# A change to a kernel

A Trainium2 kernel in Tile for eight cores. Each change is traced through the code before it is run; then its result is given, and at the end why.

## The inputs

From the reference program:

~~~python
kernel_name = 'mk_decoder_preln_d1_seqx_r4_81d2ee'
~~~

The reference program's inputs, by name, type and shape, before any split over the cores:

~~~text
x: bfloat16 [4, 512, 512]
ctx_2048: bfloat16 [4, 512, 512]
L0_attn_q_w: bfloat16 [512, 512]
L0_attn_q_b: bfloat16 [512]
L0_attn_k_w: bfloat16 [512, 512]
L0_attn_k_b: bfloat16 [512]
L0_attn_v_w: bfloat16 [512, 512]
L0_attn_v_b: bfloat16 [512]
L0_attn_o_w: bfloat16 [512, 512]
L0_attn_o_b: bfloat16 [512]
L0_ffn_W_up: bfloat16 [512, 512]
L0_ffn_W_down: bfloat16 [512, 512]
L0_ffn_W_gate: bfloat16 [8, 512]
L0_ffn_W_expert: bfloat16 [512, 512]
~~~

## The kernel

This version passes the check below.

~~~python
import ml_dtypes
import numpy as np
import concourse.bass as bass
from concourse import mybir
from concourse.masks import make_identity
from concourse.kernels.custom_comms.operand import get_peer_info
from concourse.libnrt import ArmIdentity
from concourse.replica_groups import get_hbm_peer
BF = mybir.dt.bfloat16
F32 = mybir.dt.float32
AF = mybir.ActivationFunctionType
ALU = mybir.AluOpType
PAIR = ("core_a", "core_b")
SC = 32 ** -0.5
OWN0, OWN1, KA, KB = 0, 1, 2, 3
def input_shard_spec():
    rows = (("core_a", "core_b", "hbm"), None)
    return {"x": (PAIR, None, None), "ctx_2048": (PAIR, None, None),
            "L0_attn_o_w": rows, "L0_ffn_W_up": rows, "L0_ffn_W_down": rows}
def kernel(tc, ins, outs):
    nc = tc.nc
    x, cx, out = ins["x"], ins["ctx_2048"], outs[0]
    W = {k: ins["L0_attn_%s_w" % k] for k in "qkvo"}
    Bi = {k: ins["L0_attn_%s_b" % k] for k in "qkvo"}
    gtab = np.zeros((2, 128, 2), np.float32)
    gtab[0, :, 1] = 1.0
    gtab[1, :, 0] = 1.0
    gate_dram = nc.inline_tensor(gtab, name="gate_table")
    own = ((0, 3), (1, 2))
    ktab = np.zeros((2, 128, 2, 2, 512), np.float32)
    for h in range(2):
        for a, order in enumerate((own[h] + own[1 - h], (0, 1, 2, 3))):
            kpos = np.concatenate([np.arange(128) + 128 * t for t in order])
            for q in range(2):
                ktab[h, :, a, q] = kpos[None, :] <= 128 * own[h][q] + np.arange(128)[:, None]
    keep_dram = nc.inline_tensor(ktab.astype(ml_dtypes.bfloat16), name="keep_table")
    with (
        tc.sbuf_pool(name="sb", bufs=1) as sb,
        tc.sbuf_pool(name="wk", bufs=2) as wk,
        tc.psum_pool(name="ps", bufs=2) as ps,
    ):
        xin = sb.tile([128, 2, 512], BF, name="xin")
        cin = sb.tile([128, 4, 512], BF, name="cin")
        wn = {}
        for k in ("k", "q", "v", "ex"):
            wn[k] = sb.tile([128, 4, 512], BF, name="wn_" + k)
        wsh = sb.tile([64, 3, 512], BF, name="wsh")
        wshT = sb.tile([128, 3, 4, 64], BF, name="wshT")
        wall = sb.tile([128, 8, 3, 4, 64], BF, name="wall")
        wupT = sb.tile([128, 4, 512], BF, name="wupT")
        wg = sb.tile([8, 512], BF, name="wg")
        qb = sb.tile([128, 4], BF, name="qb")
        kb = sb.tile([128, 4], BF, name="kb")
        vb = sb.tile([128, 512], BF, name="vb")
        ob = sb.tile([1, 512], BF, name="ob")
        gates = sb.tile([128, 2], F32, name="gates")
        zero = sb.tile([128, 512], BF, name="zero")
        nc.vector.memset(zero[:], 0.0)
        ones = sb.tile([1, 128], BF, name="ones")
        nc.vector.memset(ones[:], 1.0)
        def wload(eng, k, src, n=1):
            v = src[:, :].rearrange("(g p) f -> p g f", p=128)
            s = 4 // n
            for i in range(n):
                eng.dma_start(out=wn[k][:, i * s:(i + 1) * s, :], in_=v[:, i * s:(i + 1) * s, :])
        pid0 = nc.sync.partition_id()
        hs = pid0 % 2
        offs = [hs * 128, 384 - hs * 128, 128 - hs * 128, 256 - hs * 256]
        wk_v = W["k"][:, :].rearrange("(g p) f -> p g f", p=128)
        nc.scalar.dma_start(out=wn["k"][:, 0:2, :], in_=wk_v[:, 0:2, :])
        for p in range(2):
            nc.sync.dma_start(out=xin[:, p, :], in_=x[0, bass.ds(offs[p], 128), :])
        nc.sync.dma_start(out=wn["k"][:, 2:4, :], in_=wk_v[:, 2:4, :])
        wload(nc.sync, "q", W["q"], 2)
        warm = sb.tile([1, 1], F32, name="warm")
        nc.scalar.activation(warm[:], zero[0:1, 0:1], AF.Exp)
        for i, w in enumerate((W["o"], ins["L0_ffn_W_up"], ins["L0_ffn_W_down"])):
            nc.sync.dma_start(out=wsh[:, i, :], in_=w[:, :])
        wload(nc.sync, "v", W["v"])
        nc.sync.dma_start(out=kb[:], in_=Bi["k"][:].rearrange("(g p) -> p g", p=128))
        nc.sync.dma_start(out=qb[:], in_=Bi["q"][:].rearrange("(g p) -> p g", p=128))
        nc.sync.dma_start(out=vb[:], in_=Bi["v"][:].partition_broadcast(128))
        nc.sync.dma_start(out=gates[:], in_=gate_dram[bass.ds(hs, 1), :, :].rearrange("a p c -> (a p) c"))
        nc.sync.dma_start(out=ob[:], in_=Bi["o"][:].rearrange("(a f) -> a f", a=1))
        nc.sync.dma_start(out=wg[:], in_=ins["L0_ffn_W_gate"][:, :])
        def mid_loads():
            nc.gpsimd.memset(cin[0:1, :, 0:1], 0.0)
            for p in range(4):
                nc.sync.dma_start(out=cin[:, p, :], in_=cx[0, bass.ds(offs[p], 128), :])
        def late_loads():
            nc.gpsimd.memset(wn["ex"][0:1, 0, 0:1], 0.0)
            wload(nc.sync, "ex", ins["L0_ffn_W_expert"])
        ident = sb.tile([128, 128], BF, name="ident")
        make_identity(nc, ident[:])
        mb = sb.tile([128, 2, 128], BF, name="mb")
        nc.gpsimd.memset(mb[:], 0.0)
        nc.gpsimd.affine_select(mb[:], mb[:], [[0, 2], [1, 128]], ALU.is_ge, -1e30, base=0, channel_multiplier=-1)
        mhalf = sb.tile([128, 2], F32, name="mhalf")
        nc.gpsimd.memset(mhalf[:], -0.5)
        vaug = sb.tile([128, 2, 16, 33], BF, name="vaug")
        vaugR = sb.tile([128, 2, 16, 33], BF, name="vaugR")
        caug = sb.tile([128, 4, 16, 33], BF, name="caug")
        nc.gpsimd.memset(vaug[:, :, :, 32:33], 1.0)
        nc.gpsimd.memset(caug[:, :, :, 32:33], 1.0)
        vbg = sb.tile([128, 2, 16, 33], BF, name="vbg")
        cag = sb.tile([128, 16, 33], BF, name="cag")
        cbg = sb.tile([128, 16, 33], BF, name="cbg")
        hv = nc.vector.partition_id() % 2
        qsel_off = 128 - hv * 128
        early = sb.tile([1, 1], BF, name="early")
        nc.vector.tensor_copy(early[:], zero[0:1, bass.ds(qsel_off, 1)])
        def stats(parts, st=None):
            mv = wk.tile([128, 2], F32, name="mv", bufs=4)
            if st is None:
                st = wk.tile([128, len(parts), 6], F32, name="st%d" % len(parts), bufs=4)
                for i, s in enumerate(parts):
                    nc.vector.bn_stats(out=st[:, i, :], in_=s)
            nc.vector.bn_aggr(out=mv[:], in_=st[:].rearrange("p a b -> p (a b)"))
            ve = wk.tile([128, 1], F32, name="ve", bufs=4)
            nc.vector.tensor_scalar(ve[:], mv[:, 1:2], 1e-5, None, ALU.add)
            rs = wk.tile([128, 1], F32, name="rs", bufs=4)
            nc.gpsimd.tensor_tensor(rs[:], ve[:], mhalf[:, 0:1], ALU.pow)
            return mv, rs
        def dummy(dst, n=1):
            for i in range(n):
                nc.tensor.matmul(dst, zero[:, 0:128], zero[:])
        def transpose4(dst, srcs, eng, tag="m", nd=0):
            t = ps.tile([128, 4, 128], BF, name=tag)
            for i, s in enumerate(srcs):
                nc.tensor.transpose(t[:, i, :], s, ident[:])
            if eng == "act":
                nc.scalar.copy(dst, t[:])
            else:
                nc.vector.tensor_copy(dst, t[:])
        def chunks(ap):
            return [ap[:, c * 128:(c + 1) * 128] for c in range(4)]
        wT = {k: sb.tile([128, 4, 512], BF, name="wT_" + k) for k in ("k", "q", "v")}
        WT = {k: wall[:, :, i].rearrange("p r c o -> p c r o") for i, k in enumerate(("o", "up", "dn"))}
        def wtrans(k, g, eng):
            transpose4(wT[k][:, :, g * 128:(g + 1) * 128], chunks(wn[k][:, g, :]), eng)
        def wtrans2(k, a, eng, tag):
            t = ps.tile([128, 2, 4, 128], BF, name=tag)
            for g in range(2):
                for c in range(4):
                    nc.tensor.transpose(t[:, g, c, :], wn[k][:, 2 * a + g, c * 128:(c + 1) * 128], ident[:])
            dst = wT[k][:].rearrange("p c (g o) -> p g c o", g=4)[:, 2 * a:2 * a + 2]
            if eng == "act":
                nc.scalar.copy(dst, t[:])
            else:
                nc.vector.tensor_copy(dst, t[:])
        def trans16(dst, src, engs):
            t = ps.tile([128, 4, 4, 128], BF, name="s")
            for g in range(4):
                for c in range(4):
                    nc.tensor.transpose(t[:, g, c, :], src[:, g, c * 128:(c + 1) * 128], ident[:])
            for a in range(2):
                d = dst.rearrange("p c (g o) -> p g c o", g=4)[:, 2 * a:2 * a + 2]
                if engs[a] == "act":
                    nc.scalar.copy(d, t[:, 2 * a:2 * a + 2])
                else:
                    nc.vector.tensor_copy(d, t[:, 2 * a:2 * a + 2])
        xT = sb.tile([128, 4, 256], BF, name="xT")
        KT = sb.tile([128, 4, 256], BF, name="KT")
        KTR = sb.tile([128, 4, 256], BF, name="KTR")
        KTB = sb.tile([128, 4, 128], BF, name="KTB")
        QT = sb.tile([128, 4, 256], BF, name="QT")
        QS = sb.tile([128, 4, 128], BF, name="QS")
        cT = sb.tile([128, 4, 512], BF, name="cT")
        x2T = sb.tile([128, 4, 256], BF, name="x2T")
        def four(blocks, gp, rp, diag, nd, sel=False, pre=None):
            s = ps.tile([128, 2, 512], F32, name="s")
            dummy(s[:, 0, :], nd)
            if pre:
                pre()
            sv = s[:].rearrange("p i (g t q) -> p i g t q", g=2, t=2)
            for i in range(2):
                if not sel:
                    nc.tensor.matmul(sv[:, i, :, diag, :], ident[:], mb[:], start=True, stop=True)
            for gi in range(2):
                g = 2 * gp + gi
                for t, (K, q) in enumerate(blocks):
                    for i in range(2):
                        rr = slice(32 * (2 * rp + i), 32 * (2 * rp + i) + 32)
                        nc.tensor.matmul(sv[:, i, gi, t, :], K(rr, g), q(rr, g), start=sel, stop=True, skip_group_check=not sel)
            pt = wk.tile([128, 4, 2, 128], BF, name="p1", bufs=8)
            nc.scalar.activation(pt[:], s[:].rearrange("p i (g t q) -> p (i g) t q", g=2, t=2), AF.Exp, scale=SC)
            return pt
        def blk(tile, p):
            return lambda rr, g: tile[rr, g, p * 128:p * 128 + 128]
        def s1(gp, rp, sel):
            return four(((blk(KT, 0), blk(QT, 0)), (blk(KTB, 0), blk(QS, 0))), gp, rp, 0, 0, sel)
        def s2(gp, rp, nd=0):
            return four(((blk(KT, 0), blk(QT, 1)), (blk(KT, 1), blk(QT, 1))), gp, rp, 1, nd, True)
        def s3(gp, rp, sel, nd=0):
            return four(((blk(cT, 0), blk(x2T, 0)), (blk(cT, KA), blk(x2T, 0))), gp, rp, 0, nd, sel)
        def s5(rp, nd=0):
            s = ps.tile([128, 2, 512], F32, name="s")
            dummy(s[:, 0, :], nd)
            for g in range(4):
                for i in range(2):
                    rr = slice(32 * (2 * rp + i), 32 * (2 * rp + i) + 32)
                    nc.tensor.matmul(s[:, i, g * 128:g * 128 + 128], KTR[rr, g, 0:128], QT[rr, g, 128:256])
            pt = wk.tile([128, 8, 128], BF, name="p5")
            nc.scalar.activation(pt[:], s[:].rearrange("p i (g q) -> p (i g) q", g=4), AF.Exp, scale=SC)
            return pt
        def s4(g, rp, sel, nd=0):
            s = ps.tile([128, 2, 512], F32, name="s")
            dummy(s[:, 0, :], nd)
            for i in range(2):
                if not sel:
                    nc.tensor.matmul(s[:, i, 128:256], ident[:], mb[:, 0, :], start=True, stop=True)
            for p in range(4):
                for i in range(2):
                    rr = slice(32 * (2 * rp + i), 32 * (2 * rp + i) + 32)
                    nc.tensor.matmul(s[:, i, p * 128:p * 128 + 128], cT[rr, g, p * 128:p * 128 + 128], x2T[rr, g, 128:256], start=sel, stop=True, skip_group_check=not sel)
            pt = wk.tile([128, 2, 4, 128], BF, name="p4", bufs=8)
            nc.scalar.activation(pt[:].rearrange("p i t q -> p i (t q)"), s[:], AF.Exp, scale=SC)
            if sel:
                nc.gpsimd.affine_select(pt[:, :, OWN1, :], pt[:, :, OWN1, :], [[0, 2], [1, 128]], ALU.is_ge, 0.0, base=0, channel_multiplier=-1)
            return pt
        rls = [sb.tile([128, 2, 16], F32, name="rls%d" % q) for q in range(2)]
        oks = sb.tile([128, 2, 2, 16], BF, name="oks")
        onescol = sb.tile([128, 1], BF, name="onescol")
        nc.vector.memset(onescol[:], 1.0)
        flags = [sb.tile([1, 1], mybir.dt.int32, name="flag%d" % q) for q in range(2)]
        def check_rows(q):
            ge = wk.tile([128, 2, 16], F32, name="ge")
            nc.gpsimd.tensor_scalar(ge[:], rls[q][:], 1e-20, None, ALU.is_ge)
            le = wk.tile([128, 2, 16], F32, name="le")
            nc.gpsimd.tensor_scalar(le[:], rls[q][:], 1e20, None, ALU.is_le)
            nc.gpsimd.tensor_tensor(oks[:, q], ge[:], le[:], ALU.mult)
        cnts = [None, None]
        def flag_mm(q):
            cnts[q] = ps.tile([1, (q + 1) * 32], F32, name="pv")
            nc.tensor.matmul(cnts[q][:], onescol[:], oks[:, 0:q + 1].rearrange("p q a h -> p (q a h)"))
        def set_flag(q):
            low = wk.tile([1, 1], F32, name="low")
            nc.vector.tensor_reduce(low[:], cnts[q][:], mybir.AxisListType.X, ALU.min)
            nc.vector.tensor_scalar(flags[q][:], low[:], 127.5, None, ALU.is_lt)
        def pv_mm(q, a, h0, nh, terms):
            acc = ps.tile([128, 512], F32, name="pv")
            av = acc[:, 0:nh * 33].rearrange("p (h d) -> p h d", d=33)
            for hi in range(nh):
                lst = terms(h0 + hi)
                for n, (l, rh) in enumerate(lst):
                    nc.tensor.matmul(av[:, hi, :], l, rh, start=n == 0, stop=n == len(lst) - 1)
            rl = rls[q][:, a, h0:h0 + nh].rearrange("p (h o) -> p h o", o=1)
            nc.vector.reciprocal(rl, av[:, :, 32:33])
            return av, rl
        def norm(dst, av, rl):
            nc.vector.tensor_tensor(dst.rearrange("p (h d) -> p h d", d=32), av[:, :, 0:32],
                                    rl.to_broadcast([128, rl.shape[1], 32]), ALU.mult)
        def t1of(p1, h):
            g, r = h // 4, h % 4
            return p1[g // 2, r // 2], (r % 2) * 2 + g % 2
        def terms_self(q, p1, p2, p5):
            def f(h):
                g, r = h // 4, h % 4
                t1, idx = t1of(p1, h)
                if q == 0:
                    lst = [(t1[:, idx, 0, :], vaug[:, OWN0, h, :])]
                else:
                    t2, _ = t1of(p2, h)
                    lst = [(t2[:, idx, p, :], vaug[:, p, h, :]) for p in (OWN0, OWN1)]
                    lst.append((p5[r // 2][:, (r % 2) * 4 + g, :], vaugR[:, 0, h, :]))
                lst.append((t1[:, idx, 1, :], vbg[:, q, h, :]))
                return lst
            return f
        def terms_x(q, p3, p4):
            def f(h):
                g, r = h // 4, h % 4
                if q == 0:
                    t, idx = t1of(p3, h)
                    return [(t[:, idx, 0, :], caug[:, OWN0, h, :]), (t[:, idx, 1, :], cag[:, h, :])]
                t = p4[g, r // 2]
                return ([(t[:, r % 2, p, :], caug[:, p, h, :]) for p in (OWN0, OWN1, KA)]
                        + [(t[:, r % 2, KB, :], cbg[:, h, :])])
            return f
        x2 = [sb.tile([128, 512], F32, name="x2_%d" % q) for q in range(2)]
        om = [None, None]
        ctT = [None, None]
        cts = [None, None]
        def self_pv(q, hf, tf):
            if hf == 0:
                cts[q] = wk.tile([128, 512], BF, name="ct")
            av, rl = pv_mm(q, 0, hf * 8, 8, tf)
            norm(cts[q][:, hf * 256:(hf + 1) * 256], av, rl)
        def self_pre(q, nd=0):
            om[q] = ps.tile([128, 512], F32, name="m")
            dummy(om[q][:], nd)
        def self_T(q):
            ctT[q] = wk.tile([128, 4, 128], BF, name="ctT")
            transpose4(ctT[q][:], chunks(cts[q][:]), "dve", "pv")
        def self_res(q):
            nc.tensor.matmul(om[q][:], ident[:], xin[:, q, :], start=True, stop=False)
            nc.tensor.matmul(om[q][:], ones[:], ob[:], start=False, stop=False)
        def self_o(q):
            m = om[q]
            for c in range(4):
                nc.tensor.matmul(m[:], ctT[q][:, c, :], WT["o"][:, c], start=False, stop=c == 3)
            om[q] = (m, *stats([m[:]]))
        def self_norm(q):
            m, mv, rs = om[q]
            xn = wk.tile([128, 512], BF, name="xn2")
            nc.vector.tensor_scalar(xn[:], m[:], mv[:, 0:1], rs[:], ALU.subtract, ALU.mult)
            nc.scalar.copy(x2[q][:], m[:])
            return xn
        def self_tail_b(q, xn):
            transpose4(x2T[:, :, q * 128:(q + 1) * 128], chunks(xn[:]), "dve", "pv")
        mine0 = sb.tile([128, 512], BF, name="mine0")
        mine1 = [sb.tile([128, 256], BF, name="mine1%d" % n) for n in range(2)]
        mines = [sb.tile([128, 512 if n == 0 else 256], BF, name="mines%d" % n) for n in range(3)]
        mine = [[mine0[:, 0:256], mine0[:, 256:512]], [m[:] for m in mine1]]
        every0 = sb.tile([128, 8, 512], BF, name="every0")
        every1 = [sb.tile([128, 8, 256], BF, name="every1%d" % n) for n in range(2)]
        x3s = [sb.tile([128, 512], F32, name="x3_%d" % q) for q in range(2)]
        wgT = sb.tile([128, 4, 8], BF, name="wgT")
        x3st = [sb.tile([128, 4, 6], F32, name="x3st_%d" % q) for q in range(2)]
        def x_pv(q, h0, nh, tf):
            sl = slice(h0 * 32, (h0 + nh) * 32)
            ca = wk.tile([128, nh * 32], F32, name="ca%d" % nh, bufs=4)
            av, rl = pv_mm(q, 1, h0, nh, tf)
            norm(ca[:], av, rl)
            nc.vector.tensor_tensor(x3s[q][:, sl], ca[:], x2[q][:, sl], ALU.add)
            for i in range(h0 // 4, (h0 + nh) // 4):
                nc.vector.bn_stats(out=x3st[q][:, i, :], in_=x3s[q][:, i * 128:(i + 1) * 128])
        def x_center(q):
            mv = wk.tile([128, 2], F32, name="mv", bufs=4)
            nc.vector.bn_aggr(out=mv[:], in_=x3st[q][:].rearrange("p a b -> p (a b)"))
            xc = wk.tile([128, 512], BF, name="xc")
            nc.vector.tensor_scalar(xc[:], x3s[q][:], mv[:, 0:1], None, ALU.subtract)
            ve = wk.tile([128, 1], F32, name="ve", bufs=4)
            nc.vector.tensor_scalar(ve[:], mv[:, 1:2], 1e-5, None, ALU.add)
            rs = wk.tile([128, 1], F32, name="rs", bufs=4)
            nc.gpsimd.tensor_tensor(rs[:], ve[:], mhalf[:, 0:1], ALU.pow)
            return xc, rs
        F = [{}, {}]
        def ffn_T(q, xc, rs, nd=0):
            f = F[q]
            f["rs"] = rs
            f["up"] = ps.tile([128, 4, 128], F32, name="m")
            dummy(f["up"][:].rearrange("p a b -> p (a b)"), nd)
            f["nT"] = wk.tile([128, 4, 128], BF, name="nT")
            transpose4(f["nT"][:], chunks(xc[:]), "dve", "pv")
        def ffn_lg(q):
            f, rs = F[q], F[q]["rs"]
            lg = ps.tile([128, 8], F32, name="pv")
            for c in range(4):
                nc.tensor.matmul(lg[:], f["nT"][:, c, :], wgT[:, c, :], start=c == 0, stop=c == 3)
            top = wk.tile([128, 8], F32, name="top")
            nc.vector.max(out=top[:], in_=lg[:])
            nm = wk.tile([128, 1], F32, name="nm")
            nc.vector.tensor_scalar(nm[:], top[:, 0:1], rs[:], -1.0, ALU.mult, ALU.mult)
            rw = wk.tile([128, 2], F32, name="rw")
            z = wk.tile([128, 1], F32, name="z")
            nc.scalar.activation(rw[:], top[:, 0:2], AF.Exp, bias=nm[:], scale=rs[:], accum_out=z[:])
            f["rw"], f["z"] = rw, z
        def ffn_lg2(q):
            f, rs, rw, z = F[q], F[q]["rs"], F[q]["rw"], F[q]["z"]
            rz = wk.tile([128, 1], F32, name="rz")
            nc.vector.reciprocal(rz[:], z[:])
            nc.vector.tensor_scalar(rz[:], rz[:], rs[:], None, ALU.mult)
            rn = wk.tile([128, 2], F32, name="rn")
            f["sw"] = wk.tile([128, 1], F32, name="sw")
            nc.vector.tensor_scalar(rn[:], rw[:], rz[:], 0.0, ALU.mult, ALU.add, accum_out=f["sw"][:])
        def ffn_up(q, o0, o1):
            f = F[q]
            for o in range(o0, o1):
                for c in range(4):
                    nc.tensor.matmul(f["up"][:, o, :], wupT[:, c, o * 128:(o + 1) * 128], f["nT"][:, c, :], start=c == 0, stop=c == 3)
            if o1 == 4:
                f["hT"] = wk.tile([128, 4, 128], BF, name="hT")
                nc.scalar.activation(f["hT"][:], f["up"][:], AF.Relu)
        def ffn_ex(q):
            f = F[q]
            ex = ps.tile([128, 512], F32, name="pv")
            for c in range(4):
                nc.tensor.matmul(ex[:], f["nT"][:, c, :], wn["ex"][:, c, :], start=c == 0, stop=c == 3)
            f["t1"] = wk.tile([128, 512], F32, name="t1")
            nc.vector.scalar_tensor_tensor(f["t1"][:], ex[:], f["sw"][:], x3s[q][:], ALU.mult, ALU.add)
        def ffn_dn(q, n):
            f = F[q]
            sl = slice(n * 256, (n + 1) * 256)
            f["dn", n] = dn = ps.tile([128, 256], F32, name="m")
            for c in range(4):
                nc.tensor.matmul(dn[:], f["hT"][:, c, :], WT["dn"][:, c, 4 * n:4 * n + 4], start=c == 0, stop=c == 3)
        def ffn_out(q, n, dst=None):
            f = F[q]
            sl = slice(n * 256, (n + 1) * 256)
            nc.vector.scalar_tensor_tensor(mine[q][n] if dst is None else dst, f["dn", n][:], f["rs"][:], f["t1"][:, sl], ALU.mult, ALU.add)
        keep = sb.tile([128, 2, 2, 512], BF, name="keep")
        cs, csT = wn["k"], wn["q"]
        def slow_attention(a, q, dst):
            madd = wk.tile([128, 512], F32, name="madd", bufs=1)
            big = (1e30, 10000.0)[a]
            nc.vector.tensor_scalar(madd[:], keep[:, a, q], big, -big, ALU.mult, ALU.add)
            qt = (QT, x2T)[a]
            for hp in range(8):
                g = hp // 2
                s = ps.tile([128, 2, 512], F32, name="s")
                t = wk.tile([128, 2, 512], F32, name="st_s")
                for i in range(2):
                    rr = slice(32 * (2 * (hp % 2) + i), 32 * (2 * (hp % 2) + i) + 32)
                    l = qt[rr, g, q * 128:(q + 1) * 128]
                    if a == 0:
                        nc.tensor.matmul(s[:, i, 0:256], l, KT[rr, g, :])
                        nc.tensor.matmul(s[:, i, 256:512], l, KTR[rr, g, :])
                    else:
                        nc.tensor.matmul(s[:, i, :], l, csT[rr, g, :])
                for i in range(2):
                    nc.vector.scalar_tensor_tensor(t[:, i, :], s[:, i, :], SC, keep[:, a, q], ALU.mult, ALU.mult)
                    nc.vector.tensor_tensor(t[:, i, :], t[:, i, :], madd[:], ALU.add)
                nm = wk.tile([128, 2], F32, name="nm_s")
                nc.vector.tensor_reduce(nm[:], t[:], mybir.AxisListType.X, ALU.max)
                nc.vector.tensor_scalar(nm[:], nm[:], -1.0, None, ALU.mult)
                p = wk.tile([128, 2, 512], BF, name="p_s")
                z = wk.tile([128, 2, 1], F32, name="z_s")
                for i in range(2):
                    nc.scalar.activation(p[:, i, :], t[:, i, :], AF.Exp, bias=nm[:, i:i + 1], accum_out=z[:, i, :])
                tp = ps.tile([128, 2, 4, 128], BF, name="m")
                for i in range(2):
                    for k in range(4):
                        nc.tensor.transpose(tp[:, i, k, :], p[:, i, k * 128:(k + 1) * 128], ident[:])
                pT = wk.tile([128, 2, 4, 128], BF, name="pT_s")
                nc.scalar.copy(pT[:], tp[:])
                acc = ps.tile([128, 2, 32], F32, name="pv")
                for i in range(2):
                    h = 4 * g + 2 * (hp % 2) + i
                    for k in range(4):
                        v = cs[:, k, h * 32:(h + 1) * 32] if a else (vaug, vaugR)[k // 2][:, k % 2, h, 0:32]
                        nc.tensor.matmul(acc[:, i, :], pT[:, i, k, :], v, start=k == 0, stop=k == 3)
                nc.vector.reciprocal(z[:], z[:])
                h = 4 * g + 2 * (hp % 2)
                nc.vector.tensor_tensor(dst[:, h * 32:(h + 2) * 32].rearrange("p (h d) -> p h d", d=32), acc[:],
                                        z[:].to_broadcast([128, 2, 32]), ALU.mult)
        def slow_load(half):
            nc.sync.dma_start(out=keep[:], in_=keep_dram[bass.ds(half, 1)].rearrange("a p c q k -> (a p) c q k"))
            nc.sync.dma_start(out=cs[:], in_=cx[0].rearrange("(t p) f -> p t f", p=128))
        def slow_tile(q, dst):
            if q == 0:
                trans16(csT[:], cs[:], ("act", "dve"))
            cts[q] = wk.tile([128, 512], BF, name="ct")
            slow_attention(0, q, cts[q][:])
            self_pre(q)
            self_T(q)
            self_res(q)
            self_o(q)
            self_tail_b(q, self_norm(q))
            ca = wk.tile([128, 512], F32, name="ca_s", bufs=1)
            slow_attention(1, q, ca[:])
            nc.vector.tensor_tensor(x3s[q][:], ca[:], x2[q][:], ALU.add)
            for i in range(4):
                nc.vector.bn_stats(out=x3st[q][:, i, :], in_=x3s[q][:, i * 128:(i + 1) * 128])
            ffn_T(q, *x_center(q))
            ffn_lg(q)
            ffn_up(q, 0, 4)
            ffn_lg2(q)
            ffn_ex(q)
            for n in range(2):
                ffn_dn(q, n)
                ffn_out(q, n, dst[n])
        def kmm(g):
            mk = ps.tile([128, 256], F32, name="pv")
            for c in range(4):
                nc.tensor.matmul(mk[:], wT["k"][:, c, g * 128:(g + 1) * 128], xT[:, c, :], start=c == 0, stop=c == 3)
            nc.scalar.activation(KT[:, g, :], mk[:], AF.Identity, bias=kb[:, g:g + 1])
        def qmm(g):
            mq = ps.tile([128, 256], F32, name="m")
            for c in range(4):
                nc.tensor.matmul(mq[:], wT["q"][:, c, g * 128:(g + 1) * 128], xT[:, c, :], start=c == 0, stop=c == 3)
            nc.vector.tensor_scalar(QT[:, g, :], mq[:], qb[:, g:g + 1], None, ALU.add)
        def vmm(p):
            m = ps.tile([128, 512], F32, name=("pv", "m")[p % 2])
            for c in range(4):
                nc.tensor.matmul(m[:], xT[:, c, p * 128:(p + 1) * 128], wT["v"][:, c, :], start=c == 0, stop=c == 3)
            nc.vector.tensor_tensor(
                vaug[:, p, :, 0:32], m[:].rearrange("p (h d) -> p h d", d=32),
                vb[:].rearrange("p (h d) -> p h d", d=32), ALU.add)
        def ctx_cast(p):
            nc.gpsimd.tensor_copy(caug[:, p, :, 0:32], cin[:, p, :].rearrange("p (h d) -> p h d", d=32))
        def ctx2(a, eng, tag):
            t = ps.tile([128, 2, 4, 128], BF, name=tag)
            for g in range(2):
                for c in range(4):
                    nc.tensor.transpose(t[:, g, c, :], cin[:, 2 * a + g, c * 128:(c + 1) * 128], ident[:])
            dst = cT[:].rearrange("p c (g o) -> p g c o", g=4)[:, 2 * a:2 * a + 2]
            (nc.scalar.copy if eng == "act" else nc.vector.tensor_copy)(dst, t[:])
        ov = out[:, :, :].rearrange("b (t p) f -> p b t f", p=128)
        bufs = [(mine0, every0), (mine1[0], every1[0]), (mine1[1], every1[1])]
        with tc.collective(replica_groups=[list(range(8))], shared_outs=[b[:] for _, b in bufs] + [KTR[:], vaugR[:], wall[:]], sems=6) as cc:
            place = {}
            for k in range(128):
                place[ArmIdentity(k, n=128).logical] = ArmIdentity(k, n=128).pa
            def swap(dst, src, n):
                for arm in tc.SwitchCoreId([mybir.EngineType.Pool], n=128):
                    to = get_hbm_peer(arm.pa)
                    cc.remote_dma(dst, src, remote_sem=cc.sems[n], pid=to.peer_pid,
                                  routing_id=to.peer_routing_id, dma_engine_mask=to.peer_dma_mask)
                return 16
            def send(*ns, src=(mine0, *mine1)):
                for arm in tc.SwitchCoreId([mybir.EngineType.Pool], n=128):
                    rank = arm.logical % 8
                    to = get_peer_info(arm.pa, place[arm.logical - rank])
                    for n in ns if rank else ():
                        m, e = src[n], bufs[n][1]
                        cc.remote_dma(e[:, rank, :], m[:], remote_sem=cc.sems[n], pid=to.peer_pid,
                                      routing_id=to.peer_routing_id, dma_engine_mask=to.peer_dma_mask)
            def recv_store(n):
                e = bufs[n][1]
                for arm in tc.SwitchCoreId([mybir.EngineType.Pool], n=128):
                    base = arm.logical - arm.logical % 8
                    if arm.logical == base:
                        inc = sum(bin(get_peer_info(place[base + r], arm.pa).peer_dma_mask).count("1") for r in range(1, 8))
                        cc.wait_inc(cc.sems[n], inc, acquire=[e[:]])
                with tc.If(pid0 == 0):
                    m = bufs[n][0]
                    ev = e[:].rearrange("p (b h) f -> p b h f", h=2)
                    fs = slice((n - 1) * 256, n * 256) if n else slice(0, 512)
                    t0, t1 = (3, 2) if n else (0, 1)
                    nc.sync.dma_start(out=ov[:, 0, t0, fs], in_=m[:])
                    nc.sync.dma_start(out=ov[:, 1:, t0, fs], in_=ev[:, 1:, 0, :])
                    nc.sync.dma_start(out=ov[:, :, t1, fs], in_=ev[:, :, 1, :])
            with tc.manual_schedule(engines={mybir.EngineType.PE, mybir.EngineType.Pool, mybir.EngineType.DVE, mybir.EngineType.Activation}):
                wz = ps.tile([128, 512], F32, name="pv")
                for i in range(5):
                    nc.tensor.matmul(wz[:], zero[:, 0:128], zero[:])
                def select(pt, t):
                    nc.gpsimd.affine_select(pt[:, :, t, :], pt[:, :, t, :], [[0, 4], [1, 128]], ALU.is_ge, 0.0, base=0, channel_multiplier=-1)
                p1, p2, p3, p4 = {}, {}, {}, {}
                wtrans2("k", 0, "act", "m")
                dummy(wz[:], 2)
                wtrans2("k", 1, "act", "s")
                wtrans2("q", 0, "act", "m")
                st = wk.tile([128, 2, 6], F32, name="stx")
                mv = wk.tile([128, 2, 2], F32, name="mvx")
                for p in range(2):
                    nc.vector.bn_stats(out=st[:, p, :], in_=xin[:, p, :])
                for p in range(2):
                    nc.vector.bn_aggr(out=mv[:, p, :], in_=st[:, p, :])
                ve = wk.tile([128, 2], F32, name="vex")
                nc.vector.tensor_scalar(ve[:], mv[:, :, 1], 1e-5, None, ALU.add)
                rs = wk.tile([128, 2], F32, name="rsx")
                nc.gpsimd.tensor_tensor(rs[:], ve[:], mhalf[:], ALU.pow)
                xns = []
                for p in range(2):
                    xn = wk.tile([128, 512], BF, name="xn")
                    nc.vector.tensor_scalar(xn[:], xin[:, p, :], mv[:, p, 0:1], rs[:, p:p + 1], ALU.subtract, ALU.mult)
                    xns.append(xn)
                for p in range(2):
                    transpose4(xT[:, :, p * 128:(p + 1) * 128], chunks(xns[p][:]), "dve", "s")
                tw = ps.tile([128, 3, 4, 64], BF, name="m")
                for i in range(3):
                    for c in range(4):
                        nc.tensor.transpose(tw[:, i, c, :], wsh[:, i, c * 128:(c + 1) * 128], ident[0:64, 0:64])
                nc.vector.tensor_copy(wshT[:], tw[:])
                wtrans2("q", 1, "act", "m")
                for g in range(4):
                    kmm(g)
                swap(KTR[:].rearrange("p g t -> p (g t)"), KT[:].rearrange("p g t -> p (g t)"), 3)
                winc = cc.remote_dma_broadcast_einops(
                    wall[:].rearrange("p r i c o -> p r (i c o)"), wshT[:].rearrange("p i c o -> p (i c o)"),
                    remote_sem=cc.sems[5], repeat="R p f -> S p R f")
                mid_loads()
                qmm(0)
                qmm(1)
                wtrans2("v", 0, "dve", "pv")
                p2[0, 0] = s2(0, 0)
                p2[0, 1] = s2(0, 1)
                qmm(2)
                qmm(3)
                nc.vector.tensor_copy(QS[:], QT[:, :, bass.ds(qsel_off, 128)])
                select(p2[0, 0], 1)
                select(p2[0, 1], 1)
                wtrans2("v", 1, "dve", "pv")
                p2[1, 0] = s2(1, 0)
                p2[1, 1] = s2(1, 1)
                cc.wait_inc(cc.sems[3], 16, acquire=[KTR[:]])
                nc.vector.tensor_copy(KTB[:], KTR[:, :, bass.ds(qsel_off, 128)])
                select(p2[1, 0], 1)
                select(p2[1, 1], 1)
                vmm(0)
                p1[0, 0] = s1(0, 0, True)
                vmm(1)
                swap(vaugR[:].rearrange("p t h d -> p (t h d)"), vaug[:].rearrange("p t h d -> p (t h d)"), 4)
                late_loads()
                p1[0, 1] = s1(0, 1, True)
                select(p1[0, 0], 0)
                ctx2(0, "dve", "pv")
                select(p1[0, 1], 0)
                p1[1, 0] = s1(1, 0, True)
                ctx2(1, "dve", "m")
                gm = ps.tile([128, 4, 8], BF, name="pv")
                for c in range(4):
                    nc.tensor.transpose(gm[:, c, :], wg[:, c * 128:(c + 1) * 128], ident[0:8, 0:8])
                nc.vector.tensor_copy(wgT[:], gm[:])
                cc.wait_inc(cc.sems[4], 16, acquire=[vaugR[:]])
                for j in range(2):
                    nc.vector.tensor_scalar(vbg[:, j], vaugR[:, bass.ds(1 - hv, 1)].rearrange("p a h d -> p (a h) d"), gates[:, j:j + 1], None, ALU.mult)
                p1[1, 1] = s1(1, 1, False)
                select(p1[1, 0], 0)
                cc.wait_inc(cc.sems[5], winc, acquire=[wall[:]])
                for c in range(4):
                    nc.gpsimd.tensor_copy(wupT[:, c, :].rearrange("p (r o) -> p r o", o=64), WT["up"][:, c])
                tf = terms_self(0, p1, p2, None)
                self_pv(0, 0, tf)
                p5 = [s5(0)]
                self_pv(0, 1, tf)
                p5.append(s5(1))
                for p in range(4):
                    ctx_cast(p)
                self_pre(0)
                self_T(0)
                self_res(0)
                self_o(0)
                nc.gpsimd.tensor_scalar(cag[:], caug[:, KA], gates[:, 0:1], None, ALU.mult)
                tf = terms_self(1, p1, p2, p5)
                self_pv(1, 0, tf)
                xn0 = self_norm(0)
                self_pv(1, 1, tf)
                self_pre(1, 2)
                self_res(1)
                self_tail_b(0, xn0)
                self_T(1)
                p3[0, 0] = s3(0, 0, True)
                p3[0, 1] = s3(0, 1, True)
                self_o(1)
                select(p3[0, 0], 0)
                select(p3[0, 1], 0)
                p3[1, 0] = s3(1, 0, True)
                nc.gpsimd.tensor_scalar(cbg[:], caug[:, KB], gates[:, 1:2], None, ALU.mult)
                xn1 = self_norm(1)
                self_tail_b(1, xn1)
                p3[1, 1] = s3(1, 1, False)
                select(p3[1, 0], 0)
                tf = terms_x(0, p3, p4)
                x_pv(0, 0, 8, tf)
                p4[0, 0] = s4(0, 0, True)
                p4[0, 1] = s4(0, 1, True)
                x_pv(0, 8, 8, tf)
                p4[1, 0] = s4(1, 0, True)
                xc, rs0 = x_center(0)
                check_rows(0)
                p4[1, 1] = s4(1, 1, True)
                p4[2, 0] = s4(2, 0, True)
                ffn_T(0, xc, rs0)
                p4[2, 1] = s4(2, 1, True)
                p4[3, 0] = s4(3, 0, False)
                tf = terms_x(1, p3, p4)
                x_pv(1, 0, 8, tf)
                p4[3, 1] = s4(3, 1, False)
                x_pv(1, 8, 4, tf)
                ffn_lg(0)
                ffn_up(0, 0, 2)
                x_pv(1, 12, 4, tf)
                check_rows(1)
                ffn_up(0, 2, 4)
                xc, rs1 = x_center(1)
                flag_mm(0)
                ffn_lg2(0)
                set_flag(0)
                ffn_ex(0)
                ffn_T(1, xc, rs1)
                ffn_dn(0, 0)
                ffn_dn(0, 1)
                flag_mm(1)
                ffn_lg(1)
                ffn_out(0, 0)
                ffn_out(0, 1)
                bad0 = nc.values_load(flags[0][:], engines=[mybir.EngineType.Pool], min_val=0, max_val=1)
                with tc.If(bad0 == 0):
                    cc.rebase()
                    send(0)
                ffn_up(1, 0, 4)
                set_flag(1)
                ffn_lg2(1)
                ffn_ex(1)
                for n in range(2):
                    ffn_dn(1, n)
                    ffn_out(1, n)
                recv_store(0)
                safe = nc.values_load(flags[1][:], engines=[mybir.EngineType.Pool], min_val=0, max_val=1)
                with tc.If(safe == 0):
                    cc.rebase()
                    send(1, 2)
                recv_store(1)
                recv_store(2)
                ET = mybir.EngineType
                bad = nc.values_load(flags[1][:], engines=[ET.PE, ET.Activation, ET.DVE, ET.Pool, ET.SP], min_val=0, max_val=1)
                with tc.If(bad != 0):
                    slow_load(hs)
                    slow_tile(0, (mines[0][:, 0:256], mines[0][:, 256:512]))
                    slow_tile(1, (mines[1][:], mines[2][:]))
                    bad0s = nc.values_load(flags[0][:], engines=[ET.Pool], min_val=0, max_val=1)
                    with tc.If(bad0s != 0):
                        send(0, src=mines)
                    send(1, 2, src=mines)
                    with tc.If(pid0 == 0):
                        nc.sync.dma_start(out=ov[:, 0, 0, :], in_=mines[0][:])
                        for n in range(2):
                            nc.sync.dma_start(out=ov[:, 0, 3, n * 256:(n + 1) * 256], in_=mines[1 + n][:])
~~~

## The check

Each version is built for the chip and then run in the instruction-level simulator with its race detector on. The run must end, and the outputs must be finite and agree with the reference within bounds. A version can fail by a data race, a semaphore race, a deadlock, NaN or inf, wrong values, a read of memory that it has not written, or a refusal by the build. The simulator fills memory that was never written with NaN and refuses most reads of bytes that still belong to an earlier tile. Tile gives a tile its slot at its first write; tiles of one tag take their slots in the order in which the code first writes them, while other ready work may be reordered; a deadlock over slots is found when the kernel is built.

## Change 1, to the kernel above

~~~diff
--- before.py
+++ after.py
@@ -116,10 +116,8 @@
                 for i, s in enumerate(parts):
                     nc.vector.bn_stats(out=st[:, i, :], in_=s)
             nc.vector.bn_aggr(out=mv[:], in_=st[:].rearrange("p a b -> p (a b)"))
-            ve = wk.tile([128, 1], F32, name="ve", bufs=4)
-            nc.vector.tensor_scalar(ve[:], mv[:, 1:2], 1e-5, None, ALU.add)
             rs = wk.tile([128, 1], F32, name="rs", bufs=4)
-            nc.gpsimd.tensor_tensor(rs[:], ve[:], mhalf[:, 0:1], ALU.pow)
+            nc.gpsimd.scalar_tensor_tensor(rs[:], mv[:, 1:2], 1e-5, mhalf[:, 0:1], ALU.add, ALU.pow)
             return mv, rs
         def dummy(dst, n=1):
             for i in range(n):
@@ -229,14 +227,6 @@
             le = wk.tile([128, 2, 16], F32, name="le")
             nc.gpsimd.tensor_scalar(le[:], rls[q][:], 1e20, None, ALU.is_le)
             nc.gpsimd.tensor_tensor(oks[:, q], ge[:], le[:], ALU.mult)
-        cnts = [None, None]
-        def flag_mm(q):
-            cnts[q] = ps.tile([1, (q + 1) * 32], F32, name="pv")
-            nc.tensor.matmul(cnts[q][:], onescol[:], oks[:, 0:q + 1].rearrange("p q a h -> p (q a h)"))
-        def set_flag(q):
-            low = wk.tile([1, 1], F32, name="low")
-            nc.vector.tensor_reduce(low[:], cnts[q][:], mybir.AxisListType.X, ALU.min)
-            nc.vector.tensor_scalar(flags[q][:], low[:], 127.5, None, ALU.is_lt)
         def pv_mm(q, a, h0, nh, terms):
             acc = ps.tile([128, 512], F32, name="pv")
             av = acc[:, 0:nh * 33].rearrange("p (h d) -> p h d", d=33)
@@ -310,7 +300,6 @@
         mine0 = sb.tile([128, 512], BF, name="mine0")
         mine1 = [sb.tile([128, 256], BF, name="mine1%d" % n) for n in range(2)]
         mines = [sb.tile([128, 512 if n == 0 else 256], BF, name="mines%d" % n) for n in range(3)]
-        mine = [[mine0[:, 0:256], mine0[:, 256:512]], [m[:] for m in mine1]]
         every0 = sb.tile([128, 8, 512], BF, name="every0")
         every1 = [sb.tile([128, 8, 256], BF, name="every1%d" % n) for n in range(2)]
         x3s = [sb.tile([128, 512], F32, name="x3_%d" % q) for q in range(2)]
@@ -329,10 +318,8 @@
             nc.vector.bn_aggr(out=mv[:], in_=x3st[q][:].rearrange("p a b -> p (a b)"))
             xc = wk.tile([128, 512], BF, name="xc")
             nc.vector.tensor_scalar(xc[:], x3s[q][:], mv[:, 0:1], None, ALU.subtract)
-            ve = wk.tile([128, 1], F32, name="ve", bufs=4)
-            nc.vector.tensor_scalar(ve[:], mv[:, 1:2], 1e-5, None, ALU.add)
             rs = wk.tile([128, 1], F32, name="rs", bufs=4)
-            nc.gpsimd.tensor_tensor(rs[:], ve[:], mhalf[:, 0:1], ALU.pow)
+            nc.gpsimd.scalar_tensor_tensor(rs[:], mv[:, 1:2], 1e-5, mhalf[:, 0:1], ALU.add, ALU.pow)
             return xc, rs
         F = [{}, {}]
         def ffn_T(q, xc, rs, nd=0):
@@ -342,18 +329,27 @@
             dummy(f["up"][:].rearrange("p a b -> p (a b)"), nd)
             f["nT"] = wk.tile([128, 4, 128], BF, name="nT")
             transpose4(f["nT"][:], chunks(xc[:]), "dve", "pv")
-        def ffn_lg(q):
+        def ffn_lg(q, flag=False):
             f, rs = F[q], F[q]["rs"]
-            lg = ps.tile([128, 8], F32, name="pv")
+            n = (q + 1) * 32
+            lg = ps.tile([128, 8 + n], F32, name="pv")
             for c in range(4):
-                nc.tensor.matmul(lg[:], f["nT"][:, c, :], wgT[:, c, :], start=c == 0, stop=c == 3)
-            top = wk.tile([128, 8], F32, name="top")
-            nc.vector.max(out=top[:], in_=lg[:])
-            nm = wk.tile([128, 1], F32, name="nm")
-            nc.vector.tensor_scalar(nm[:], top[:, 0:1], rs[:], -1.0, ALU.mult, ALU.mult)
+                nc.tensor.matmul(lg[:, 0:8], f["nT"][:, c, :], wgT[:, c, :], start=c == 0, stop=c == 3)
+            if flag:
+                nc.tensor.matmul(lg[0:1, 8:8 + n], onescol[:], oks[:, 0:q + 1].rearrange("p q a h -> p (q a h)"))
+            f["top"] = wk.tile([128, 8], F32, name="top")
+            nc.vector.max(out=f["top"][:], in_=lg[:, 0:8])
+            f["nm"] = wk.tile([128, 1], F32, name="nm")
+            nc.vector.tensor_scalar(f["nm"][:], f["top"][:, 0:1], rs[:], -1.0, ALU.mult, ALU.mult)
+            if flag:
+                low = wk.tile([1, 1], F32, name="low")
+                nc.vector.tensor_reduce(low[:], lg[0:1, 8:8 + n], mybir.AxisListType.X, ALU.min)
+                nc.vector.tensor_scalar(flags[q][:], low[:], 127.5, None, ALU.is_lt)
+        def ffn_rw(q):
+            f, rs = F[q], F[q]["rs"]
             rw = wk.tile([128, 2], F32, name="rw")
             z = wk.tile([128, 1], F32, name="z")
-            nc.scalar.activation(rw[:], top[:, 0:2], AF.Exp, bias=nm[:], scale=rs[:], accum_out=z[:])
+            nc.scalar.activation(rw[:], f["top"][:, 0:2], AF.Exp, bias=f["nm"][:], scale=rs[:], accum_out=z[:])
             f["rw"], f["z"] = rw, z
         def ffn_lg2(q):
             f, rs, rw, z = F[q], F[q]["rs"], F[q]["rw"], F[q]["z"]
@@ -371,23 +367,27 @@
             if o1 == 4:
                 f["hT"] = wk.tile([128, 4, 128], BF, name="hT")
                 nc.scalar.activation(f["hT"][:], f["up"][:], AF.Relu)
-        def ffn_ex(q):
+        def ffn_ex(q, n=None, tag="s"):
             f = F[q]
-            ex = ps.tile([128, 512], F32, name="pv")
+            sl = slice(0, 512) if n is None else slice(n * 256, (n + 1) * 256)
+            w = sl.stop - sl.start
+            f["ex", n] = ex = ps.tile([128, w], F32, name=tag)
             for c in range(4):
-                nc.tensor.matmul(ex[:], f["nT"][:, c, :], wn["ex"][:, c, :], start=c == 0, stop=c == 3)
-            f["t1"] = wk.tile([128, 512], F32, name="t1")
-            nc.vector.scalar_tensor_tensor(f["t1"][:], ex[:], f["sw"][:], x3s[q][:], ALU.mult, ALU.add)
-        def ffn_dn(q, n):
+                nc.tensor.matmul(ex[:], f["nT"][:, c, :], wn["ex"][:, c, sl], start=c == 0, stop=c == 3)
+        def ffn_t1(q, n=None):
             f = F[q]
-            sl = slice(n * 256, (n + 1) * 256)
-            f["dn", n] = dn = ps.tile([128, 256], F32, name="m")
+            sl = slice(0, 512) if n is None else slice(n * 256, (n + 1) * 256)
+            f["t1", n] = wk.tile([128, sl.stop - sl.start], F32, name="t1_%d" % (n is None))
+            nc.vector.scalar_tensor_tensor(f["t1", n][:], f["ex", n][:], f["sw"][:], x3s[q][:, sl], ALU.mult, ALU.add)
+        def ffn_dn(q, n=None, tag="m"):
+            f = F[q]
+            r = slice(0, 8) if n is None else slice(4 * n, 4 * n + 4)
+            f["dn", n] = dn = ps.tile([128, 64 * (r.stop - r.start)], F32, name=tag)
             for c in range(4):
-                nc.tensor.matmul(dn[:], f["hT"][:, c, :], WT["dn"][:, c, 4 * n:4 * n + 4], start=c == 0, stop=c == 3)
-        def ffn_out(q, n, dst=None):
+                nc.tensor.matmul(dn[:], f["hT"][:, c, :], WT["dn"][:, c, r], start=c == 0, stop=c == 3)
+        def ffn_out(q, n, dst):
             f = F[q]
-            sl = slice(n * 256, (n + 1) * 256)
-            nc.vector.scalar_tensor_tensor(mine[q][n] if dst is None else dst, f["dn", n][:], f["rs"][:], f["t1"][:, sl], ALU.mult, ALU.add)
+            nc.vector.scalar_tensor_tensor(dst, f["dn", n][:], f["rs"][:], f["t1", n][:], ALU.mult, ALU.add)
         keep = sb.tile([128, 2, 2, 512], BF, name="keep")
         cs, csT = wn["k"], wn["q"]
         def slow_attention(a, q, dst):
@@ -453,10 +453,12 @@
                 nc.vector.bn_stats(out=x3st[q][:, i, :], in_=x3s[q][:, i * 128:(i + 1) * 128])
             ffn_T(q, *x_center(q))
             ffn_lg(q)
+            ffn_rw(q)
             ffn_up(q, 0, 4)
             ffn_lg2(q)
-            ffn_ex(q)
             for n in range(2):
+                ffn_ex(q, n)
+                ffn_t1(q, n)
                 ffn_dn(q, n)
                 ffn_out(q, n, dst[n])
         def kmm(g):
@@ -639,44 +641,43 @@
                 x_pv(0, 8, 8, tf)
                 p4[1, 0] = s4(1, 0, True)
                 xc, rs0 = x_center(0)
-                check_rows(0)
                 p4[1, 1] = s4(1, 1, True)
                 p4[2, 0] = s4(2, 0, True)
+                tf = terms_x(1, p3, p4)
+                x_pv(1, 0, 4, tf)
+                p4[2, 1] = s4(2, 1, True)
+                check_rows(0)
                 ffn_T(0, xc, rs0)
-                p4[2, 1] = s4(2, 1, True)
                 p4[3, 0] = s4(3, 0, False)
-                tf = terms_x(1, p3, p4)
-                x_pv(1, 0, 8, tf)
+                x_pv(1, 4, 4, tf)
                 p4[3, 1] = s4(3, 1, False)
+                ffn_lg(0, True)
+                ffn_rw(0)
                 x_pv(1, 8, 4, tf)
-                ffn_lg(0)
                 ffn_up(0, 0, 2)
                 x_pv(1, 12, 4, tf)
-                check_rows(1)
                 ffn_up(0, 2, 4)
                 xc, rs1 = x_center(1)
-                flag_mm(0)
-                ffn_lg2(0)
-                set_flag(0)
+                check_rows(1)
                 ffn_ex(0)
                 ffn_T(1, xc, rs1)
-                ffn_dn(0, 0)
-                ffn_dn(0, 1)
-                flag_mm(1)
-                ffn_lg(1)
-                ffn_out(0, 0)
-                ffn_out(0, 1)
+                ffn_dn(0, None, "s")
+                ffn_lg(1, True)
+                ffn_rw(1)
+                ffn_lg2(0)
+                ffn_t1(0)
+                ffn_out(0, None, mine0[:])
                 bad0 = nc.values_load(flags[0][:], engines=[mybir.EngineType.Pool], min_val=0, max_val=1)
                 with tc.If(bad0 == 0):
                     cc.rebase()
                     send(0)
                 ffn_up(1, 0, 4)
-                set_flag(1)
                 ffn_lg2(1)
-                ffn_ex(1)
                 for n in range(2):
+                    ffn_ex(1, n, "pv")
+                    ffn_t1(1, n)
                     ffn_dn(1, n)
-                    ffn_out(1, n)
+                    ffn_out(1, n, mine1[n][:])
                 recv_store(0)
                 safe = nc.values_load(flags[1][:], engines=[mybir.EngineType.Pool], min_val=0, max_val=1)
                 with tc.If(safe == 0):
~~~

### Trace

1. The diff, hunk by hunk.
 - `stats`: `ve` goes; `rs` comes from one `nc.gpsimd.scalar_tensor_tensor` on `mv[:, 1:2]`, 1e-5 and `mhalf`.
 - `cnts`, `flag_mm`, `set_flag` and the list `mine` are removed.
 - `x_center`: same `rs` rewrite.
 - `ffn_lg`: tile `lg` becomes [128, 8+n] on tag "pv", with an optional count matmul into `lg[0:1, 8:8+n]` and the flag write; the Exp moves to `ffn_rw`.
 - `ffn_ex` is split into `ffn_ex` and `ffn_t1`; `ffn_ex` and `ffn_dn` gain a column index and tag; `t1` becomes tags `t1_0` and `t1_1`; `ffn_out` takes `dst`.
 - `slow_tile`: calls the new pieces.
 - Main tail: reordered; `x_pv(1, 0, 8)` becomes two four-head calls.

2. Is the new Pool operand set legal and right? All three tensors are fp32 [128, 1] in SBUF, so the Trainium skill's rule that GpSimd cannot touch PSUM is respected. The order is (var + 1e-5) then pow with in1 = -0.5, the same value as `tensor_scalar` followed by `tensor_tensor(..., ALU.pow)`. Pool already ran pow as op1's equivalent in the `rsx` line. The skill does not say which fused forms Pool takes, so a refusal by the builder remains a small residue; nothing printed shows one.

3. Who writes `mv` before Pool reads it? `nc.vector.bn_aggr(out=mv[:], ...)` writes both columns. The dependency DVE to Pool is tracked through the tile, where formerly it ran through `ve`. `mv` has 4 buffers, and its uses are two `stats` and two `x_center` before the slow path, so no early reuse occurs there.

4. Does the count matmul damage the logits in its bank? For q=0, `lg` is 40 fp32 = 160 bytes; for q=1, 72 fp32 = 288 bytes; each lies in one bank. The four logit matmuls end with `stop=c == 3`. The count matmul then starts its own group on partition 0, columns 8 to 39 or 8 to 71. By the skill's PSUM page, a starting matmul clears bits over the bank in that quadrant, not data, and no logit matmul follows. The logits survive.

5. Is anything unwritten read from `lg`? `nc.vector.max` reads `lg[:, 0:8]`, written on all 128 partitions. `tensor_reduce` reads `lg[0:1, 8:8+n]`, written by the count matmul when `flag` holds. Partitions 1 to 127 of columns 8 and up are never read. With `flag` false (slow path) columns 8 and up are untouched and unread.

6. Is `oks` complete at each count? `check_rows(0)` stands after both `x_pv(0, ...)` calls and reads `rls[0]`: a=0 from `self_pv(0, 0)` and `self_pv(0, 1)`, a=1 from heads 0-7 and 8-15. `ffn_lg(0, True)` follows and takes `oks[:, 0:1]`, 32 columns. `check_rows(1)` follows `x_pv(1, 12, 4)`; heads 0, 4, 8 and 12 in fours cover 16. `ffn_lg(1, True)` takes 64 columns. The 127.5 threshold is kept against a full count of 128. Each flag is written before its `values_load`.

7. Does the split of `x_pv(1, 0, 8)` leave a hole or use a probability tile too early? `x_pv(1, 0, 4)` covers g=0 and needs `p4[0, 0]` and `p4[0, 1]`. `x_pv(1, 4, 4)` needs `p4[1, 0]` and `p4[1, 1]`, `x_pv(1, 8, 4)` needs `p4[2, *]`, and `x_pv(1, 12, 4)` needs `p4[3, *]`. All are made earlier in code. `x3st[1]` gets i = 0, 1, 2, 3, one per call, before `x_center(1)`. `ca4` now has four uses and four buffers.

8. PSUM slots under the fixed engine order: could a writer wait on a reader that comes later in the code?
 - "pv": x_pv(1,0,4), nT0 transpose, x_pv(1,4,4), lg0, x_pv(1,8,4), x_pv(1,12,4), nT1 transpose, lg1, ex(1,0), ex(1,1). Each is consumed within its own function or by `ffn_t1(1, n)` on the next line; lg's last reader, the reduce, is inside `ffn_lg`.
 - "s": s4(3,0), s4(3,1), ex0, dn0. The two s4 tiles are freed by their Exp, ex0 and dn0 take the two slots, and `ffn_t1(0)` and `ffn_out(0, ...)` read them; no third "s" write precedes those reads.
 - "m": up0 (first written in `ffn_up(0, 0, 2)`), up1, dn(1,0), dn(1,1). The Relu on up0 precedes up1; dn(1,0) takes up0's slot, and dn(1,1) takes up1's after its Relu.
 Every wait points backward in the code, so no cycle forms.

9. Bank sizes: `ex` of [128, 512] fp32 is 2048 bytes in a 4096-byte "s" slot; `dn` is 64 * 8 = 512 fp32, one bank. The rhs `WT["dn"][:, c, 0:8]` is 8 x 64 = 512 columns in the same r, o order as the two former halves. "s", "m" and "pv" remain 4 + 2 + 2 = 8 banks.

10. Small tags with two buffers: `rw`, `z`, `top` and `nm` are now alive for q=0 and q=1 at once, because `ffn_lg2(0)` comes after `ffn_rw(1)`. That is exactly two tiles each. `sw`, `nT`, `hT` and `xc` likewise have two. `rs` has four: two from `self_o`, two from `x_center`. A third `rw` arises only in the slow path, after `ffn_lg2(1)`.

11. SBUF: `t1` was 4096 bytes; now `t1_1` takes 4096 and `t1_0` 2048, while `ve` gives back 128. The printed tiles of pool `sb`, padded to 32 bytes, add to 123680. Pool `wk` adds to 85824: p1 and p4 at 16384 each, p5 4096, slow tiles `madd`, `st_s`, `p_s`, `pT_s`, `ca_s` 20480 with their two 64-byte statistics beside them, FFN and norm tiles the rest. The total is 209504 bytes. About 208 KiB is about 212,800, so about 3,300 bytes remain.

12. Do sends and stores still see complete data? `ffn_out(0, None, mine0[:])` writes all 512 columns; `send(0)` and `recv_store(0)` name `mine0`. `ffn_out(1, n, mine1[n][:])` writes each half before `send(1, 2)`. The `If` conditions, semaphore counts and `recv_store` order are unchanged. In the slow path `dst[n]` is passed for both n, with keys `("ex", n)`, `("t1", n)` and `("dn", n)` set before their reads. No caller of a removed name remains in the printed code.

13. Weighing: no fault was followed to a failure. The riskiest new access is the count matmul into the logits' bank, closed by `stop=c == 3` before it and by reads limited to `lg[:, 0:8]` and `lg[0:1, 8:8+n]`. The remaining doubts are the fused pow on Pool and the SBUF margin of about 3,300 bytes. The forecast is that this version passes.

Verdict before the run: it passes the check (chance of passing: 82 in 100).

### Result

The version was refused by the build.

~~~text
ValueError: I-859: Engine Pool is invalid for TensorScalarPtr instruction. Must be DVE. A scalar_tensor_tensor runs only on the Vector engine (DVE), and the compiler refuses the program. Use nc.vector.scalar_tensor_tensor
~~~

## Trying a fix

The message, I-859, says that engine Pool is invalid for the TensorScalarPtr instruction and that scalar_tensor_tensor runs only on the Vector engine. Change 1 put `nc.gpsimd.scalar_tensor_tensor(rs[:], mv[:, 1:2], 1e-5, mhalf[:, 0:1], ALU.add, ALU.pow)` in two places, `stats` and `x_center`, where the kernel had an add into `ve` on the Vector engine and a Pool power. Both fused lines break the rule, so both need mending. A repair can form (variance + 1e-5) to the power -0.5 with instructions that Pool takes. The kernel already runs one-operation `nc.gpsimd.tensor_scalar` in `check_rows`, and `nc.gpsimd.tensor_tensor` with `ALU.pow` for `rsx`. Using these two keeps the chain on Pool. Moving the fused line to the Vector engine would rest on a power there, which no printed line uses.

~~~diff
--- before.py
+++ after.py
@@ -118,5 +118,7 @@
             nc.vector.bn_aggr(out=mv[:], in_=st[:].rearrange("p a b -> p (a b)"))
             rs = wk.tile([128, 1], F32, name="rs", bufs=4)
-            nc.gpsimd.scalar_tensor_tensor(rs[:], mv[:, 1:2], 1e-5, mhalf[:, 0:1], ALU.add, ALU.pow)
+            ve = wk.tile([128, 1], F32, name="ve", bufs=4)
+            nc.gpsimd.tensor_scalar(ve[:], mv[:, 1:2], 1e-5, None, ALU.add)
+            nc.gpsimd.tensor_tensor(rs[:], ve[:], mhalf[:, 0:1], ALU.pow)
             return mv, rs
         def dummy(dst, n=1):
@@ -320,5 +322,7 @@
             nc.vector.tensor_scalar(xc[:], x3s[q][:], mv[:, 0:1], None, ALU.subtract)
             rs = wk.tile([128, 1], F32, name="rs", bufs=4)
-            nc.gpsimd.scalar_tensor_tensor(rs[:], mv[:, 1:2], 1e-5, mhalf[:, 0:1], ALU.add, ALU.pow)
+            ve = wk.tile([128, 1], F32, name="ve", bufs=4)
+            nc.gpsimd.tensor_scalar(ve[:], mv[:, 1:2], 1e-5, None, ALU.add)
+            nc.gpsimd.tensor_tensor(rs[:], ve[:], mhalf[:, 0:1], ALU.pow)
             return xc, rs
         F = [{}, {}]
~~~

No scalar_tensor_tensor remains on Pool, and both replacement forms already stand in the passing kernel. The four `ve` buffers take back 128 bytes, which leaves about 3,200 of the about 3,300 that the trace counted. Each `ve` is read by the next Pool line, so no slot waits on later code. The build stopped early, so the reordered tail, its PSUM slots and the count matmul in the logits' bank are still untested; their recount shows no fault. Chance of passing: 85 in 100.

The patched version passed the check.

The run confirms that the build takes both two-step Pool forms and that the patched version passes the whole check, the reordered tail included; it was not run on a chip. The patch cures the fault for the check. The add stays off the Vector engine and only the fusion into one instruction is given up. That "both replacement forms already stand" is true of the instructions, but no printed Pool `tensor_scalar` used `ALU.add` before. No other Pool line is fused this way.

## Why change 1 failed

The deciding rule pairs an instruction with an engine, and it comes from the build's message; shapes, dtypes and memory play no part. Before the change the same value came from two instructions, a Vector `tensor_scalar` into `ve` and a Pool `tensor_tensor` for the power, so neither helper met the rule. Either fused line alone is enough for a refusal, and the message does not name which was met first.

On a chip. The build refuses this version, so no program exists and nothing reaches a chip.

The trace in hindsight. Step 2 reached the line and closed it wrongly. It tested operand memory and arithmetic, then leaned on "Pool already ran pow as op1's equivalent in the `rsx` line". That line is a `nc.gpsimd.tensor_tensor`, a different instruction, so it vouches for the ALU operation and not for the fused form. The remaining doubt was named "a small residue", and the verdict was 82 in 100.

The printed code gave a hint, though not the rule: in the first kernel every `scalar_tensor_tensor`, in `ffn_ex`, `ffn_out` and `slow_attention`, is on `nc.vector`. The fused Pool form had no precedent.

Step 10's "A third `rw` arises only in the slow path" holds, but its claim that `rw`, `z`, `top` and `nm` are all alive for q=0 and q=1 at once is right only for `rw` and `z`, which `ffn_lg2(0)` reads. The `top` and `nm` of q=0 are last read in `ffn_rw(0)`, which comes before `ffn_lg(1)`. Step 1 also says that `ffn_dn` gains a column index, yet it already took `n`; the change lets `n` default to None, and only the tag is a new parameter. Neither slip bears on the refusal.

To carry over. When a change fuses two operations into one `scalar_tensor_tensor`, check that this instruction exists on the engine named; a passing `tensor_tensor` with the same ALU operation on Pool does not show it.
